# A change to a kernel

A Trainium2 kernel in raw Bass. Each change is traced through the code before it is run; then its result is given, and at the end why.

## The inputs

The reference program's inputs, by name, type and shape:

~~~text
x: float32 [16, 256, 512]
ctx_2048: float32 [16, 256, 512]
g_xattn: float32 [2]
g_ffn: float32 [2]
L0_xattn_ssm_kernel: float32 [32, 512]
L0_xattn_D: float32 [32]
L0_ffn_sim_matrix: float32 [512, 32]
L0_ffn_gates: float32 [32]
L0_ffn_w_q: float32 [32, 64, 512]
L0_ffn_w_k: float32 [32, 64, 512]
L0_ffn_w_v: float32 [32, 64, 512]
L0_ffn_o_weights: float32 [32, 64, 512]
L1_ffn_w_router: float32 [512, 8]
L1_ffn_w_fc: float32 [8, 512, 512]
L1_ffn_w_proj: float32 [8, 512, 512]
~~~

## The kernel

This version passes the check below. Parts that the changes do not touch are left out, as marked.

~~~python
import numpy as np
from contextlib import ExitStack
import concourse.bass as bass
from concourse import mybir
F32 = mybir.dt.float32
F32R = mybir.dt.float32r
I32 = mybir.dt.int32
U32 = mybir.dt.uint32
ALU = mybir.AluOpType
ACT = mybir.ActivationFunctionType
AX = mybir.AxisListType
P = 128
B, T, C = 16, 256, 512
# ... lines 14 to 21 left out
HQ, HR = 4, EH // 4
# ... lines 23 to 33 left out
class Chain:
    def __init__(self, sem, eng):
        self.sem, self.eng, self.n = sem, eng, 0
# ... lines 37 to 40 left out
    def wait(self, count=None):
        self.eng.wait_ge(self.sem, self.n if count is None else count)
# ... lines 43 to 45 left out
    def restart(self):
        self.wait()
        self.eng.sem_clear(self.sem)
# ... lines 49 to 52 left out
def _build(nc, a, out, whole):
# ... lines 54 to 89 left out
    earlier = sb(whole, "earlier7", [P, P])
# ... lines 91 to 105 left out
    def load_keys(sp, j, u):
        for n, src in enumerate((KHu, KLu, KHu)):
            sp.dma_start(ks[u][n * HD1:(n + 1) * HD1], src[j]).then_inc(s_ld[u], 16)
    def load_queries(sp, j, u):
        for n, src in enumerate((QHu, QHu, QLu)):
            sp.dma_start(qs[u][n * HD1:(n + 1) * HD1], src[j]).then_inc(s_ld[u], 16)
    def first_operands(sp, to, parts, signal, lo, hi):
        for n, src in enumerate(parts):
# ... lines 114 to 119 left out
    with ExitStack() as era1:
# ... lines 121 to 154 left out
        with ExitStack() as st:
# ... lines 156 to 171 left out
            def after(signal, eng, n):
                if n > 0:
                    eng.wait_ge(signal, n)
# ... lines 175 to 195 left out
            def _(dve):
                def look(n):
                    for g, (lo, hi) in enumerate(LOADS1):
# ... lines 199 to 243 left out
            def _(pool):
# ... lines 245 to 257 left out
                for g, (lo, hi) in enumerate(SETS):
# ... lines 259 to 263 left out
            def _(act):
# ... lines 265 to 282 left out
                for g, (lo, hi) in enumerate(SETS):
# ... lines 284 to 302 left out
        with ExitStack() as st:
# ... lines 304 to 335 left out
            def _(pool):
                m = CB * B8
                def turned(h, half):
                    for part, (lo, hi) in enumerate(PARTS):
# ... lines 340 to 359 left out
            def _(act):
# ... lines 361 to 365 left out
                def keep(h, half):
                    for part, (lo, hi) in enumerate(PARTS):
# ... lines 368 to 384 left out
            def _(pe):
                pe.sem_inc(s_y, 4)
                pe.sem_inc(s_tt, 4)
                with pe.Fori(0, H0 // 2) as i:
# ... lines 389 to 409 left out
            def _(dve):
# ... lines 411 to 448 left out
                with dve.Fori(0, H0 // 2) as i:
# ... lines 450 to 454 left out
        with ExitStack() as st:
# ... lines 456 to 462 left out
            ROUND = [2 * (2 * p + w) + th for p in ORDER for th in range(TH) for w in range(2)]
            SEEN = UNITS - 12
            LATE = sorted(ROUND[SEEN:])
# ... lines 466 to 471 left out
            spread = ap(room, 0, [[E0, UNITS], [1, E0]])
# ... lines 473 to 476 left out
            member = sb(st, "member3", [P, B])
# ... lines 478 to 494 left out
            ones = sb(st, "ones4", [P, B])
# ... lines 496 to 506 left out
            RB = sb(st, "RB", [P, HQ * B])
# ... lines 508 to 512 left out
            p_o = [[pk[2 + i][w * HQ * B:(w + 1) * HQ * B, :] for w in range(2)] for i in range(2)]
            pc = pk[4:6]
            py = [pk[6:8], pk[0:2], pk[2:4]]
            (s_con, s_in4, s_act, s_e0, s_ot, s_t1, s_x1, s_bn, s_mv, s_t2, s_ev, s_gs, s_rs, s_srm, s_ctr, s_dve, s_pe,
             s_sr, s_rm, s_rb, s_wp, s_wd, s_wp2, s_wa, s_hold, s_back, s_pc, s_cb, s_py, s_q, s_ql, s_part, s_sum) = [
                sem(n + "_3", st) for n in (
                    "s_con", "s_in4", "s_act", "s_e0", "s_ot", "s_t1", "s_x1", "s_bn", "s_mv", "s_t2", "s_ev", "s_gs", "s_rs",
# ... lines 520 to 525 left out
            CONS = 4 + HQ
# ... lines 527 to 536 left out
            def after(signal, eng, count):
                if count > 0:
                    eng.wait_ge(signal, count)
            @block.sync
            def _(sp):
                sp.dma_start(sim, a["sim"].rearrange("(k p) e -> p k e", p=P)).then_inc(s_in4, 16)
                sp.dma_start(eg, a["eg"].partition_broadcast(B)).then_inc(s_in4, 16)
                for n in range(HR // GR):
                    for hq in range(HQ):
                        sp.dma_start(WV[hq * E0:(hq + 1) * E0, n * GR:(n + 1) * GR, :],
                                     a["w_v"][:, hq * HR + n * GR:hq * HR + (n + 1) * GR, :]).then_inc(s_wvo[n], 16)
                for n, b in enumerate(HELD):
# ... lines 549 to 552 left out
                for n in range(HR // GR):
                    sp.wait_ge(s_wvo[n], 16 * HQ)
                    for hq in range(HQ):
                        sp.dma_start(WOin[hq * E0:(hq + 1) * E0, n * GR:(n + 1) * GR],
                                     a["w_o"][:, hq * HR + n * GR:hq * HR + (n + 1) * GR, :]).then_inc(s_wvo[n], 16)
                for n in range(HR // GR):
                    sp.wait_ge(s_wa, (n + 1) * GP)
                    for w in range(2):
                        for hq in range(HQ):
                            lo = hq * HR + n * GR + w
                            sp.dma_start(WO[:, lo:lo + GR - 1:2, :],
                                         WOS[(w * HQ + hq) * B:(w * HQ + hq + 1) * B, n]).then_inc(s_wst, 16)
                sp.wait_ge(s_wst, 16 * 2 * HQ * HR // GR)
                def load(s):
                    p = ORDER[s]
                    after(s_py, sp, 2 * TH * (s - 3))
                    sp.dma_start(wo[s % 4], WO[2 * p:2 * p + 2].rearrange("b h c -> (b h) c")).then_inc(s_w[s % 4], 16)
                def store(b):
                    sp.wait_ge(s_ql, b + 1)
                    for part, to in ((qh, QH), (ql, QL)):
                        sp.dma_start(to[b].rearrange("(th p) c -> p th c", p=P), part[b]).then_inc(s_kept, 16)
                for s in range(4):
                    load(s)
                sp.wait_ge(s_wp2, HRP)
                for n, b in enumerate(HELD):
                    sp.dma_start(rows_of(b), X1[n].rearrange("(th p) c -> p th c", p=P)).then_inc(s_back, 16)
                for s in range(PAIRSB):
                    if s + 4 < PAIRSB:
                        load(s + 4)
                store(0)
                sp.wait_ge(s_pc, 2 * PAIRSB)
                first_operands(sp, ks, (KHu, KLu, KHu), s_ld[0], 0, 1)
                first_operands(sp, ks, (KHu, KLu, KHu), s_rest, 1, NH)
                sp.wait_ge(s_kept, 32)
                first_operands(sp, qs, (QHu, QHu, QLu), s_ld[0], 0, 1)
                first_operands(sp, qs, (QHu, QHu, QLu), s_rest, 1, NH)
            @block.gpsimd
            def _(pool):
                def take(j):
                    after(s_t1, pool, j - 2)
                    pool.tensor_copy(ot[j % 3].rearrange("p k (h j) -> p k h j", j=HD0), turned(j)).then_inc(s_ot, 1)
                def newton(n, of, lo, hi, to):
                    steps = Chain(s_rs, pool)
                    steps.n = STEPS * n
                    r, w = guess[:, lo:hi], work[:, lo:hi]
                    pool.wait_ge(s_gs, 2 * n + 2)
                    steps.link(pool.tensor_scalar(w, mv[of][:, lo:hi, 1], EPS, None, ALU.add))
                    steps.link(pool.tensor_tensor(w, w, r, ALU.mult))
                    steps.link(pool.tensor_tensor(w, w, r, ALU.mult))
                    steps.link(pool.tensor_scalar(w, w, -0.5, 1.5, ALU.mult, ALU.add))
                    steps.link(pool.tensor_tensor(to, r, w, ALU.mult))
                    return steps
                def first(q):
                    lo, hi = GROUPS3[q]
                    steps = newton(q, 0, lo, hi, rstd[:, lo:hi])
                    steps.inc(pool.tensor_copy(ap(spread, lo * E0 + lo // 4, [[4 * E0 + 1, (hi - lo) // 4], [E0, 4]]),
                                               ap(rstd, lo, [[4, (hi - lo) // 4], [1, 4]])))
                    steps.link(pool.tensor_scalar(gr[:, lo:hi], rstd[:, lo:hi], gates[:, 2:3], None, ALU.mult))
                def next_roots():
                    n = 2 * TH
                    steps = newton(LAST + 1, 1, 0, n, root_of[:, 0:n])
                    steps.link(pool.tensor_tensor(shift_of[:, 0:n], mv[1][:, 0:n, 0], root_of[:, 0:n], ALU.mult))
# ... lines 615 to 632 stand in the diff
                first(LAST - 1)
                def add_row(n):
                    j = ROUND[2 * n + 1]
                    pool.wait_ge(s_part, n + 1)
                    if j // TH in HELD:
                        pool.wait_ge(s_back, 16 * len(HELD))
                    pool.tensor_tensor(row(j), row(j), part[n % 4], ALU.add).then_inc(s_sum, 1)
                for s in range(PAIRSB):
                    for n in range(TH * s, TH * s + TH):
                        add_row(n)
                    if s == 2:
                        next_roots()
            @block.tensor
            def _(pe):
                def back(j):
                    pe.wait_ge(s_ot, j + 1)
                    after(s_x1, pe, j - 2)
                    for k in range(CB):
                        m = pe.transpose(px[j % 3][:, k * P:(k + 1) * P], ot[j % 3][:, k, :], ident)
                    m.then_inc(s_t1, 1)
                def forth(j):
                    pe.wait_ge(s_x1, j + 1)
                    after(s_ev, pe, j - 2)
                    for k in range(CB):
                        m = pe.transpose(ph[j % 3][:, k * P:(k + 1) * P], ap(XN, j * ROW + k * P, [[1, P]]), ident)
                    m.then_inc(s_t2, 1)
                def means(i):
                    q = [lo <= 4 * i < hi for lo, hi in GROUPS3].index(True)
                    pe.wait_ge(s_rs, STEPS * q + STEPS - 1)
                    for g in range(4):
                        m = pe.matmul(pS[g * E0:(g + 1) * E0, :], spread[:, 4 * i + g, :], row(4 * i + g),
                                      start=(i == 0), stop=(i == UNITS // 4 - 1))
                    m.then_inc(s_srm, 1)
                def affinity_norms():
                    pe.wait_ge(s_e0, 1)
                    pe.wait_ge(s_con, 4)
                    for k in range(CB):
                        m = pe.matmul(p_e, ones, sim2[:, k, :], start=(k == 0), stop=(k == CB - 1))
                    m.then_inc(s_pe, 1)
                def inner(s):
                    p = ORDER[s]
                    after(s_cb, pe, s - 1)
                    for k in range(CB):
                        for w in range(2):
                            b = 2 * p + w
                            m = pe.matmul(pc[s % 2][w * EH:(w + 1) * EH, 0:T].rearrange("p (h j) -> p h j", j=HD0),
                                          WM[:, b, k, :], columns_of(b, k), start=(k == 0), stop=(k == CB - 1))
                            if k == CB - 1:
                                m.then_inc(s_pc, 1)
                def outer(s):
                    pe.wait_ge(s_cb, s + 1)
                    pe.wait_ge(s_w[s % 4], 16 * (s // 4) + 16)
                    for th in range(TH):
                        n = TH * s + th
                        after(s_x1, pe, UNITS + n - 2 if n > 2 else 0)
                        after(s_part, pe, n - 2)
                        for w in range(2):
# ... lines 690 to 704 left out
                for k in range(CB):
                    m = pe.matmul(p_srt[:, k * B:(k + 1) * B], mid[:, k * P:(k + 1) * P], member, start=True, stop=True)
# ... lines 707 to 710 left out
                for k in range(CB):
                    m = pe.matmul(p_n, sr2[:, k, :], ones[:, 0:1], start=(k == 0), stop=(k == CB - 1))
# ... lines 713 to 716 left out
                for g in range(HQ):
# ... lines 718 to 723 left out
                for i in range(HRP):
                    if i % GP == 0:
                        pe.wait_ge(s_wvo[i // GP], 2 * 16 * HQ)
                    after(s_wa, pe, i - 1)
                    for w in range(2):
                        m = pe.matmul(p_o[i % 2][w], RB, WOin[:, 2 * i + w, :], start=True, stop=True)
                    m.then_inc(s_wp2, 1)
                for r in range(HR):
                    if r >= 4 and r % 2 == 0:
                        pe.wait_ge(s_wd, r - 2)
                    for k in range(CB):
                        m = pe.matmul(p_v[r // 2 % 2][:, 4 * (r % 2) + k, :], WV[:, r, k * P:(k + 1) * P], RB, start=True, stop=True)
# ... lines 736 to 747 left out
            def _(dve):
# ... lines 749 to 755 left out
                def last_roots():
# ... lines 757 to 768 left out
                    steps.inc(dve.tensor_copy(ap(spread, lo * E0 + lo // 4, [[4 * E0 + 1, (hi - lo) // 4], [E0, 4]]),
# ... lines 770 to 819 left out
                dve.wait_ge(s_con, CONS)
# ... lines 821 to 836 left out
                for g in range(HQ):
                    chain.inc(dve.tensor_copy(RB[g * E0:(g + 1) * E0, g * B:(g + 1) * B], p_rm[g * E0:(g + 1) * E0, :]))
                chain.wait()
                dve.sem_inc(s_rb, 1)
                for r in range(HR):
                    dve.wait_ge(s_wp, r // 2 + 1)
                    dve.tensor_copy(ap(WM, r, [[EH, CB], [HR, HQ], [CB * EH, B]]),
                                    p_v[r // 2 % 2][:, 4 * (r % 2):4 * (r % 2) + 4, :].rearrange("p k (q b) -> p k q b", q=HQ)
# ... lines 845 to 874 left out
            def _(act):
# ... lines 876 to 879 left out
                def weights(n):
                    r = n % HR
                    act.wait_ge(s_act, 1 + n)
                    if n < HR:
                        act.wait_ge(s_wvo[r // GR], 16 * HQ)
# ... lines 885 to 897 left out
                for j in range(UNITS):
# ... lines 899 to 901 left out
                    for g, (lo, hi) in enumerate(GROUPS3):
# ... lines 903 to 948 left out
    s_con = sem("s_con")
# ... lines 950 to 953 left out
    ROOTED = 7
    SQUARE = 2 * NH * CB
    CONSTANTS = ROOTED + 9 + E1 + 1
# ... lines 957 to 975 left out
    with ExitStack() as st:
# ... lines 977 to 979 left out
        ones = sb(st, "ones6", [P, HD1])
# ... lines 981 to 983 left out
        s_late, s_late_root, s_second = [sem(n + "_6", st) for n in ("s_late", "s_late_root", "s_second")]
# ... lines 985 to 990 left out
        GROUPS = UNITS // G
        QUAD = 4
        QUADS = UNITS // QUAD
        CHUNKS = 2 * GROUPS
        PICKS = 2 * G
        EARLY = UNITS - 4
        xT = [ap(WP, n * C, [[1, QUAD * P]]) for n in range(2 * CB)]
        lgT = [WF[:, 7, i] for i in range(2)]
        eq = sb(st, "eq7", [P, G, E1])
        lg2 = sb(st, "lg27", [P, G, E1])
        which = sb(st, "which7", [P, GROUPS, 2, G, E1])
        taken = [sb(st, f"taken7{i}", [P, G, E1]) for i in range(2)]
        first, nextbest, mark, pm2 = (sb(st, n + "7", [P, G]) for n in ("first", "next", "mark", "pm2"))
        e2, gap, wgt = (sb(st, n + "7", [P, GROUPS, G]) for n in ("e2", "gap", "wgt"))
        more = sb(st, "more7", [P, E1])
        chosen = sb(st, "chosen7", [P, 2, G, E1])
        rank, high, inside, value, weight = (sb(st, n + "7", [P, GROUPS, 2, G]) for n in ("rank", "high", "inside", "value", "weight"))
        ranki = sb(st, "ranki7", [P, 2, G], I32)
        tile = sb(st, "tile7", [P, GROUPS * PICKS])
        numbers = sb(st, "numbers7", [P, UNITS + 1 + P])
        Ni = sb(st, "Ni7", [P, E1], I32)
        t8 = {n: sb(st, n + "_7t", [P, E1]) for n in ("nt", "incl", "base")}
        t88 = sb(st, "t88_7", [P, E1, E1])
        owner = sb(st, "owner7", [1, TILES9])
        fold = sb(st, "fold7", [P, E1])
        idm, padid, count = numbers[:, 0:UNITS], numbers[:, UNITS:UNITS + 1], numbers[:, UNITS + 1:]
        ROOM = GROUPS * PICKS * P
        R = [ap(XN, (c + 6) % CHUNKS * G * P, [[P, G], [1, P]]) for c in range(CHUNKS)]
        VW = [ap(XN, ROOM + n * G * 2 * TILES9, [[2 * TILES9, G], [TILES9, 2], [1, TILES9]]) for n in range(4)]
        Q = [ap(XN, ROOM + (8 + n) * G * TILES9, [[TILES9, G], [1, TILES9]]) for n in range(4)]
        chosen_all = ap(XN, ROOM + 12 * G * TILES9, [[E1, GROUPS * PICKS], [1, E1]])
        above = ap(XN, ROOM + 12 * G * TILES9 + GROUPS * PICKS * E1, [[E1, TILES9], [1, E1]])[0:1]
        def by_expert(bank):
            return bank[:, 0:G * E1].rearrange("p (n e) -> p n e", e=E1)
        pT = [pA[0][:, i] for i in range(2)]
        pLg = [pA[1][:, i] for i in range(2)]
        pM = [by_expert(pB[0]), by_expert(pB[2])]
        pP = by_expert(pB[1])
        pS = pO[:, 0:2 * TILES9].rearrange("p (v q) -> p v q", v=2)
        pN = pO[:, C - E1:]
        (s_t, s_ev, s_l, s_lg, s_m, s_gap, s_e2, s_took, s_pos, s_in, s_R, s_dve, s_cnt, s_Q, s_V, s_W, s_pl,
         s_slots) = [
            sem(n + "_7", st) for n in ("s_t", "s_ev", "s_l", "s_lg", "s_m", "s_gap", "s_e2", "s_took", "s_pos",
                                        "s_in", "s_R", "s_dve", "s_cnt", "s_Q", "s_V", "s_W", "s_pl", "s_slots")]
        xc, ys = ([ap(XN, (3 + 2 * n + i) * C, [[1, C]]) for i in range(2)] for n in range(2))
        hq = ap(XN, 7 * C, [[1, C]])
        pX, pH = ([bank[:, i] for i in range(2)] for bank in pA)
        pX = [bank.rearrange("p (k n) -> p k n", n=P) for bank in pX]
        pY = [pB[2], pO]
        s_xt, s_xc, s_h, s_hr, s_hq, s_low, s_w9, s_y, s_ys = [sem(n + "_9", st) for n in (
            "s_xt", "s_xc", "s_h", "s_hr", "s_hq", "s_low", "s_w", "s_y", "s_ys")]
        def after(signal, eng, n):
            if n > 0:
                eng.wait_ge(signal, n)
        block = st.enter_context(nc.Block())
        TRIP = 4
        TILES = NH * CB
# ... lines 1048 to 1055 stand in the diff
        LEAD = 5
        LOADS = 6
# ... lines 1058 to 1066 stand in the diff
                body(UNITS - TRIP + u, trips - 1, u)
        def exists(j):
            return not isinstance(j, int) or 0 <= j < UNITS
        def following(j, i, u, n=1):
            return j + n, i + (u + n) // TRIP, (u + n) % TRIP
        def place(s, h):
            return NH * s + h + (1 if NH * s + h >= SUM else 0)
        def made(j, n):
            if isinstance(j, int) and j == 0:
                return n + 1 if n < SUM else n
            return RING * j + n
        def wait(eng, signal, count):
            if not isinstance(count, int) or count > 0:
                eng.wait_ge(signal, count)
        def ahead(j, i, u, beat):
            n = 2 * LEAD + beat
            return following(j, i, u, 1 + n // TILES) + (n % TILES,)
        @block.sync
        def _(sp):
            def load(j, u):
                load_keys(sp, j, u)
                load_queries(sp, j, u)
            def store_query(j):
                sp.wait_ge(s_ql, j - 3)
                sp.dma_start(QHr[j], nexth).then_inc(s_qs, 16)
                sp.dma_start(QLr[j], nextl).then_inc(s_qs, 16)
            def load_values(j, u):
                sp.dma_start(vt[u], a["v_t"][j]).then_inc(s_v[u], 16)
            def store(j, u):
                sp.wait_ge(s_x3, j + 1)
                sp.dma_start(X3[j], ap(XN, j * ROW, [[1, C]])).then_inc(s_st[u], 16)
            def store_normed(j):
                sp.wait_ge(s_norm, j + 1)
                late = isinstance(j, int) and j >= EARLY
                sp.dma_start(XDu[j], ap(XN, j * ROW, [[1, C]])).then_inc(s_xe if late else s_xd, 16)
            def shift(j, u):
                sp.wait_ge(s_sp, 3 * j + 3)
                for n in range(P // HD1):
                    rows = qs[u][NS:NS + 2].rearrange("r h m -> r (h m)")
                    sp.dma_start(ap(rows, n * HD1, [[P, NH * CB], [1, HD1]]),
                                 ap(turned[n * SQUARE:(n + 1) * SQUARE], 0, [[HD1, 1], [1, HD1]])).then_inc(s_md, 16)
            def body(j, i, u):
                before, n = exists(j - 1), (u + TRIP - 1) % TRIP
                if exists(j + 3):
                    if before:
                        sp.wait_ge(s_b, TILES * j)
                        sp.sem_inc(s_go, 1)
                        sp.wait_ge(s_qs, 32 * j)
                    load(j + 3, n)
                if exists(j + 1):
                    shift(j + 1, (u + 1) % TRIP)
                if exists(j + 4):
                    store_query(j + 4)
                if exists(j - 2):
                    store(j - 2, (u + 2) % TRIP)
                if exists(j + 3):
                    if before:
                        sp.wait_ge(s_av, CB * j)
                    load_values(j + 3, n)
                if exists(j - 4):
                    store_normed(j - 4)
# ... lines 1128 to 1139 left out
            unit_loop(sp, body)
# ... lines 1141 to 1144 left out
            store(UNITS - 2, TRIP - 2)
            sp.wait_ge(s_b, TILES * UNITS)
            load_proj(4)
            store(UNITS - 1, TRIP - 1)
            for n, e in enumerate((5, 6, 7, 2, 3)):
# ... lines 1150 to 1163 left out
            sp.wait_ge(s_con, CONSTANTS)
            sp.dma_start(out["out"][B * T:], pad).then_inc(s_pad, 16)
            sp.dma_start(XD[B * T:], pad).then_inc(s_pad, 16)
            for u in range(TRIP):
                sp.wait_ge(s_st[u], 16 * UNITS // TRIP)
            sp.wait_ge(s_pad, 48)
        @block.gpsimd
        def _(pool):
            chain = Chain(s_con, pool)
            def rows_roots(lo, hi, signal, count=2):
                root, moved, w, rows = (v[:, lo:hi] for v in (root_of, shift_of, root_work, row_mv))
                pool.wait_ge(signal, count)
                chain.link(pool.tensor_scalar(w, rows[:, :, 1], EPS, None, ALU.add))
                chain.link(pool.tensor_tensor(w, w, root, ALU.mult))
                chain.link(pool.tensor_tensor(w, w, root, ALU.mult))
                chain.link(pool.tensor_scalar(w, w, -0.5, 1.5, ALU.mult, ALU.add))
                chain.link(pool.tensor_tensor(root, root, w, ALU.mult))
                chain.link(pool.tensor_tensor(moved, rows[:, :, 0], root, ALU.mult))
                chain.link(pool.tensor_scalar(moved, moved, -1.0, None, ALU.mult))
            pool.memset(wr, 0.0).then_inc(s_one, 1)
            pool.wait_ge(s_one, 1)
            pool.memset(ones, 1.0).then_inc(s_one, 1)
            def key_rows(u):
                pool.wait_ge(s_one, u + 2)
                pool.memset(ks[u][NS:P], 1.0).then_inc(s_one, 1)
            for u in range(2):
                key_rows(u)
            pool.wait_ge(s_one, 4)
            pool.wait_ge(s_second, 2)
            pool.tensor_tensor(second_low.bitcast(F32R), second, second_high, ALU.subtract).then_inc(s_second, 1)
            pool.wait_ge(s_second, 3)
            for u in range(2, 4):
                key_rows(u)
            pool.wait_ge(s_one, 6)
            def constants():
                chain.link(pool.memset(pad, 0.0))
                chain.link(pool.iota(numi[:, 0:UNITS], [[P, UNITS]], base=-B * T, channel_multiplier=1))
                chain.link(pool.iota(numi[:, UNITS:UNITS + 1], [[1, 1]], base=B * T, channel_multiplier=1))
                chain.link(pool.iota(numi[:, UNITS + 1:], [[1, P]], base=0, channel_multiplier=0))
                chain.link(pool.memset(earlier, 1.0))
                chain.link(pool.memset(every, 1.0))
                chain.link(pool.memset(upto, 1.0))
                chain.link(pool.affine_select(out=earlier.bitcast(F32R), in_=earlier, compare_op=ALU.is_gt, fill=0.0, base=0,
                                              pattern=[[1, P]], channel_multiplier=-1))
                chain.link(pool.affine_select(out=upto, in_=upto, compare_op=ALU.is_ge, fill=0.0, base=0,
                                              pattern=[[1, E1], [-1, E1]], channel_multiplier=0))
                for e in range(E1):
                    chain.link(pool.memset(power[:, e:e + 1], float(E1 - e)))
                chain.link(pool.memset(run[0], 0.0))
            def refine(j, u):
                pool.wait_ge(s_root, 2 * j + 4)
                r = guess[u]
                pool.sem_inc(s_go, 1)
                pool.tensor_scalar(work[u], mv[u][:, 1:2], EPS, r, ALU.add, ALU.mult).then_inc(s_rs, 1)
                pool.wait_ge(s_rs, 4 * j + 1)
                pool.sem_inc(s_go, 1)
                pool.tensor_scalar(work[u], work[u], r, -0.5, ALU.mult, ALU.mult).then_inc(s_rs, 1)
                pool.wait_ge(s_rs, 4 * j + 2)
                pool.sem_inc(s_go, 1)
                pool.tensor_scalar(rstd[u], work[u], 1.5, r, ALU.add, ALU.mult).then_inc(s_rs, 1)
                pool.wait_ge(s_rs, 4 * j + 3)
                pool.sem_inc(s_go, 1)
                pool.tensor_scalar(shift[u], mv[u][:, 0:1], rstd[u], -1.0, ALU.mult, ALU.mult).then_inc(s_rs, 1)
                pool.wait_ge(s_rs, 4 * j + 4)
            def add_row(j):
                pool.wait_ge(s_att, j + 1)
                row = ap(XN, j * ROW, [[1, C]])
                pool.tensor_tensor(row, row, att, ALU.add).then_inc(s_x3, 1)
                pool.wait_ge(s_x3, j + 1)
            def query_low(j):
                pool.wait_ge(s_q, 2 * j - 6)
                pool.wait_ge(s_sp, 3 * (j - 3) + 3)
                pool.sem_inc(s_go, 1)
# ... lines 1237 to 1245 stand in the diff
                wait(pool, s_sum, 2 * j - 1)
                for n in range(2):
                    pool.tensor_tensor(part_sum[:, 2 * n:2 * n + 2], pt[0][:, 2 * n:2 * n + 2], pt[1][:, 2 * n:2 * n + 2],
                                       ALU.add).then_inc(s_add, 1)
                    pool.wait_ge(s_add, 4 * j + n + 1)
                pool.wait_ge(s_exp, made(j, place(2, NH - 1)))
                for n in range(2):
                    pool.tensor_tensor(part_sum[:, 2 * n:2 * n + 2], part_sum[:, 2 * n:2 * n + 2], pt[2][:, 2 * n:2 * n + 2],
                                       ALU.add).then_inc(s_add, 1)
                    pool.wait_ge(s_add, 4 * j + n + 3)
                if exists(j - 1):
                    add_row(j - 1)
            rows_roots(2 * TH, LATE[0], s_root)
            constants()
            unit_loop(pool, body)
            add_row(UNITS - 1)
            for u in range(TRIP):
                refine(UNITS - TRIP + u, u)
            def weights():
                pool.wait_ge(s_gap, GROUPS + 1)
                chain.link(pool.tensor_scalar(weight[:, :, 0], wgt, gates[:, 3:4], None, ALU.mult))
                chain.link(pool.tensor_tensor(weight[:, :, 1], weight[:, :, 0], e2, ALU.mult))
                pool.sem_inc(s_gap, 1)
            weights()
            pool.wait_ge(s_slots, 2)
            pool.wait_ge(s_xd, 16 * EARLY)
            pool.wait_ge(s_xe, 16 * TRIP)
            pool.wait_ge(s_pad, 48)
            for j in range(3):
                gather(pool, j)
            for j in range(TILES9):
                if j + 3 < TILES9:
                    after(s_xt, pool, j + 1)
                    gather(pool, j + 3)
                pool.wait_ge(s_ys, j + 1)
                after(s_added, pool, 16 * j)
                pool.indirect_dma_start(out=out["out"], out_offset=bass.IndirectOffsetOnAxis(ap=slots[:, j:j + 1], axis=0),
                                        in_=ys[j % 2], in_offset=None, compute_op=ALU.add).then_inc(s_added, 16)
            pool.wait_ge(s_added, 16 * TILES9)
        @block.tensor
        def _(pe):
            def score(j, i, u, t):
                if not exists(j):
                    return
                n, half = t // 2, t % 2
                if isinstance(j, int) and j == 0 and t == CB:
                    pe.wait_ge(s_rest, 16 * LOADS)
                elif t == 0:
                    pe.wait_ge(s_ld[u], 16 * LOADS * i + 16 * LOADS)
                if half == 0:
                    wait(pe, s_red, DUOS * j + n - 1)
                h, m0 = t // CB, t % CB * P
                m = pe.matmul(pA[n % 2][:, half, :], qs[u][0:NS, h, m0:m0 + P].bitcast(F32R), ks[u][0:NS, h, :].bitcast(F32R),
                              start=True, stop=True)
                if half:
                    m.then_inc(s_a, 1)
# ... lines 1302 to 1320 left out
            def sums(j, to):
                pe.wait_ge(s_add, 4 * j + 4)
                pe.wait_ge(s_exp, made(j, place(CB - 1, NH - 1)))
                for rows, last in ((part_sum, False), (pt[CB - 1], True)):
                    for h in range(NH):
                        m = pe.matmul(to[h * HD1:(h + 1) * HD1, :], ones, rows[:, h, :], start=not last, stop=last)
                    m.then_inc(s_sum, 1)
            def body(j, i, u):
                before = following(j, i, u, -1)
                for beat in range(TILES):
                    if beat in EARLY_AT:
                        score(*ahead(j, i, u, beat))
                    if beat == SUM and exists(j - 1):
                        pe.wait_ge(s_exp, made(j, SUM - 3))
                        sums(j - 1, pB[SUM % 3])
                    second(j, u, beat // NH, beat % NH)
                    if beat not in EARLY_AT:
                        score(*ahead(j, i, u, beat))
                    if beat == 3 and exists(j - 1):
                        values(*before, 2)
                    if beat == 11 and exists(j - 1):
                        values(*before, 3)
                    if beat == 15:
                        values(j, i, u, 0)
                        values(j, i, u, 1)
# ... lines 1346 to 1356 left out
            unit_loop(pe, body)
            values(UNITS - 1, UNITS // TRIP - 1, TRIP - 1, 2)
            values(UNITS - 1, UNITS // TRIP - 1, TRIP - 1, 3)
# ... lines 1360 to 1399 left out
            pe.wait_ge(s_con, CONSTANTS)
# ... lines 1401 to 1441 left out
                        m = pe.matmul(pH[j % 2][:, b * P:(b + 1) * P], fc[j % 2][:, k * C + b * P:k * C + b * P + P], xc[j % 2][:, k * P:(k + 1) * P],
                                      start=(k == 0), stop=(k == CB - 1))
                if hi == CB:
                    m.then_inc(s_h, 1)
            def down(j):
                pe.wait_ge(s_low, 2 * j + 2)
                after(s_ys, pe, j - 1)
                for k in range(CB):
                    rows = slice(k * P, (k + 1) * P)
                    weights = slice(k * C, (k + 1) * C)
                    for n, (picks, proj) in enumerate(((hh, wph[j % 2]), (hh, wpl), (hl, wph[j % 2]))):
                        m = pe.matmul(pY[j % 2], picks[j % 2][:, rows].bitcast(F32R), proj[:, weights].bitcast(F32R),
                                      start=(k == 0 and n == 0), stop=(k == CB - 1 and n == 2))
                m.then_inc(s_y, 1)
            stir(pe, idle, 20)
            across(0)
            up(0, 0, 2)
            across(1)
            up(0, 2, CB)
            for j in range(TILES9):
                if j + 1 < TILES9:
                    up(j + 1)
                if j + 2 < TILES9:
                    across(j + 2)
                down(j)
        @block.scalar
        def _(act):
            act.preload_act_table_set("natural_log_exp_and_others")
            def logarithm(j, rows):
                act.wait_ge(s_sum, 2 * j + 2)
                wait(act, s_inv, j)
                act.activation(lns, rows, ACT.Ln).then_inc(s_exp, 1)
            def inverse(j):
                act.wait_ge(s_exp, made(j + 1, SUM) if exists(j + 1) else RING * UNITS)
                wait(act, s_att, j)
                act.activation(inv, lns, ACT.Exp, scale=-1.0).then_inc(s_inv, 1)
            def root(j, u, n):
                if n == 0:
                    act.wait_ge(s_mv, j + 1)
                    act.activation(lnv[u], mv[u][:, 1:2], ACT.Ln, bias=eps).then_inc(s_root, 1)
                else:
                    act.wait_ge(s_root, 2 * j + 3)
                    act.activation(guess[u], lnv[u], ACT.Exp, scale=-0.5).then_inc(s_root, 1)
            def norm(j, i, u):
                act.wait_ge(s_rs, 4 * j + 4)
                act.wait_ge(s_st[u], 16 * i + 16)
                row = ap(XN, j * ROW, [[1, C]])
                act.activation(row, row, ACT.Identity, scale=rstd[u], bias=shift[u]).then_inc(s_norm, 1)
            def query(j):
                wait(act, s_ql, j - 4)
                act.activation(nextq, ap(XN, j * ROW, [[1, C]]), ACT.Identity, scale=ap(root_of, j, [[1, 1]]),
                               bias=ap(shift_of, j, [[1, 1]])).then_inc(s_q, 1)
            def query_high(j):
                act.wait_ge(s_q, 2 * j - 7)
                wait(act, s_qs, 32 * j - 128)
                act.activation(nexth.bitcast(F32R), nextq, ACT.Copy).then_inc(s_q, 1)
# ... lines 1498 to 1504 stand in the diff
                    if s < CB - 1:
                        wait(act, s_add, 4 * j - 2 if s < 2 else 4 * j)
                    else:
                        wait(act, s_sum, 2 * j)
                    for h in range(NH):
                        k, n = NH * s + h, place(s, h)
                        act.wait_ge(s_b, TILES * j + k + 1)
                        act.activation(pt[s][:, h, :], pB[n % 3], ACT.Exp, scale=SCALE1).then_inc(s_exp, 1)
                        if k == 0 and exists(j + 4):
                            query_high(j + 4)
                        if k == 4 and exists(j - 4):
                            norm(j - 4, i - 1, u)
                        if k == SUM - 1 and exists(j - 1):
                            logarithm(j - 1, pB[SUM % 3])
                        if k == 10 and exists(j - 1):
                            inverse(j - 1)
# ... lines 1521 to 1530 stand in the diff
                act.activation(shift_of[:, lo:hi], row_mv[:, lo:hi, 1], ACT.Ln, bias=eps).then_inc(signal, 1)
                act.wait_ge(signal, made + 1)
                act.activation(root_of[:, lo:hi], shift_of[:, lo:hi], ACT.Exp, scale=-0.5).then_inc(signal, 1)
            for th in range(TH):
                n = TH + th
                e = act.activation(second[:, th, :], ap(XN, n * ROW, [[1, C]]), ACT.Identity,
                                   scale=root_of[:, n:n + 1], bias=shift_of[:, n:n + 1])
            e.then_inc(s_second, 1)
            act.wait_ge(s_second, 1)
            act.activation(second_high.bitcast(F32R), second, ACT.Copy).then_inc(s_second, 1)
            rows_roots(2 * TH, LATE[0], s_root)
            act.wait_ge(s_con, ROOTED)
            unit_loop(act, body)
            def columns(n):
                act.wait_ge(s_t, n + 1)
                after(s_l, act, n // CB - 1)
                act.activation(xT[n % (2 * CB)], pT[n % 2], ACT.Copy).then_inc(s_ev, 1)
            def logits(g):
                act.wait_ge(s_l, g + 1)
                after(s_m, act, g - 1)
                act.activation(lgT[g % 2], pLg[g % 2], ACT.Copy).then_inc(s_lg, 1)
            for n in range(CB):
                columns(n)
            logarithm(UNITS - 1, pB[2])
            inverse(UNITS - 1)
            for q in range(QUADS):
                if q + 1 < QUADS:
                    for n in range(CB):
                        columns(CB * (q + 1) + n)
                logits(q)
                if q < TRIP:
                    norm(EARLY + q, UNITS // TRIP - 1, q)
                if q + 1 < TRIP:
                    for n in range(2):
                        root(EARLY + q + 1, q + 1, n)
            act.wait_ge(s_gap, GROUPS)
            act.activation(e2, gap, ACT.Exp).then_inc(s_e2, 1)
            act.wait_ge(s_gap, GROUPS + 2)
            for c in range(CHUNKS):
                act.wait_ge(s_Q, c + 1)
                after(s_pl, act, c - 3)
                for n in range(G):
                    act.activation(VW[c % 4][:, n, 1, :], Q[c % 4][:, n, :], ACT.Copy,
                                   scale=ap(weight, c * G + n, [[1, 1]])).then_inc(s_W, 1)
            def fc_at(j):
                e = act.value_load(TEi[0:1, j:j + 1], min_val=0, max_val=(E1 - 1) * CB * C)
                after(s_h, act, j - 1)
                act.activation(fc[j % 2], ap(WF, e, [[1, CB * C]]), ACT.Copy).then_inc(s_w9, 1)
            def proj_high(j):
                e = act.value_load(TEi[0:1, j:j + 1], min_val=0, max_val=(E1 - 1) * CB * C)
                after(s_y, act, j - 1)
                act.activation(wph[j % 2].bitcast(F32R), ap(WP, e, [[1, CB * C]]), ACT.Copy).then_inc(s_w9, 1)
            def picks_above(j):
                act.wait_ge(s_h, j + 1)
                after(s_low, act, max(2 * j - 1, 2 * min(j, 1)))
                act.activation(hq, pH[j % 2], ACT.Relu).then_inc(s_hr, 1)
# ... lines 1587 to 1608 left out
        def _(dve):
# ... lines 1610 to 1648 left out
            def late_row(k):
                dve.bn_stats(late6[:, k, :], ap(XN, LATE[k] * ROW, [[1, C]])).then_inc(s_late, 1)
                dve.wait_ge(s_late, 2 * k + 1)
                dve.bn_aggr(row_mv[:, LATE[k], :], late6[:, k, :]).then_inc(s_late, 1)
            def body(j, i, u):
                for beat in range(1, TILES, 2):
                    to = ahead(j, i, u, beat)
                    reduce(*to[:3], to[3] // 2)
                    if isinstance(j, int) and LATE_AT.get((j, beat)) is not None:
                        late_row(LATE_AT[j, beat])
                    if beat == 3 and exists(j - 4):
                        refine(j - 4, u)
                    if beat == 15 and exists(j - 2):
                        measure(j - 2, (u + 2) % TRIP)
                    if beat == 11 and exists(j - 1):
                        scale(j - 1)
# ... lines 1665 to 1668 left out
            unit_loop(dve, body)
            chain = Chain(s_dve, dve)
            link, inc = chain.link, chain.inc
            def spread(view):
                return ap(view, 0, [[1, G], [0, E1]])
            levels = ap(power, 0, [[0, G], [1, E1]])
            def pick(g):
# ... lines 1676 to 1678 left out
                link(dve.tensor_tensor(eq, lg, spread(first), ALU.is_equal))
                link(dve.tensor_tensor(eq, eq, levels, ALU.mult))
                link(dve.tensor_reduce(mark, eq, op=ALU.max, axis=AX.X))
                link(dve.tensor_tensor(one, eq, spread(mark), ALU.is_equal))
# ... lines 1683 to 1685 left out
                link(dve.tensor_tensor(eq, lg2, spread(nextbest), ALU.is_equal))
# ... lines 1687 to 1689 left out
                link(dve.tensor_tensor(two, eq, spread(pm2), ALU.is_equal))
# ... lines 1691 to 1722 left out
                link(dve.tensor_tensor(t8["base"], t8["incl"], t8["nt"], ALU.subtract))
# ... lines 1724 to 1732 left out
            dve.wait_ge(s_con, CONSTANTS)
            link(dve.tensor_copy(numbers, numi))
            measure(UNITS - 2, TRIP - 2)
            scale(UNITS - 1)
            measure(UNITS - 1, TRIP - 1)
# ... lines 1738 to 1746 left out
            dve.wait_ge(s_xe, 16 * TRIP)
# ... lines 1748 to 1838 left out
~~~

## The check

Each version is built for the chip and then run in the instruction-level simulator with its race detector on. The run must end, and the outputs must be finite and agree with the reference within bounds. A version can fail by a data race, a semaphore race, a deadlock, NaN or inf, wrong values, a read of memory that it has not written, or a refusal by the build. The simulator fills memory that was never written with NaN and refuses most reads of bytes that still belong to an earlier tile.

## Change 1, to the kernel above

~~~diff
--- before.py
+++ after.py
@@ -615,18 +615,23 @@
                     steps.link(pool.tensor_scalar(shift_of[:, 0:n], shift_of[:, 0:n], -1.0, None, ALU.mult))
                 for j in range(3):
                     take(j)
-                pool.memset(spread, 0.0).then_inc(s_con, 1)
-                pool.memset(member, 0.0).then_inc(s_con, 1)
-                pool.memset(ones, 1.0).then_inc(s_con, 1)
-                pool.memset(RB, 0.0).then_inc(s_con, 1)
-                pool.wait_ge(s_con, 4)
-                for g in range(HQ):
+                def members(g):
                     rows = member[g * E0:(g + 1) * E0, :]
+                    pool.wait_ge(s_con, 4 + g)
                     pool.affine_select(out=rows, in_=rows, compare_op=ALU.not_equal, fill=1.0, base=g // 2,
                                        pattern=[[-1, B]], channel_multiplier=2).then_inc(s_con, 1)
-                    pool.wait_ge(s_con, 5 + g)
                 for j in range(3, UNITS):
                     take(j)
+                    if j == 4:
+                        pool.memset(spread, 0.0).then_inc(s_con, 1)
+                    if j == 6:
+                        pool.memset(member, 0.0).then_inc(s_con, 1)
+                        pool.memset(ones, 1.0).then_inc(s_con, 1)
+                        pool.memset(RB, 0.0).then_inc(s_con, 1)
+                    if 7 <= j < 7 + HQ:
+                        members(j - 7)
+                    if j == 12:
+                        pool.wait_ge(s_con, 4 + HQ)
                     for g, (lo, hi) in enumerate(GROUPS3):
                         if j == hi + 6:
                             first(g)
@@ -1048,8 +1053,7 @@
         SHIFTS = 16 * P // HD1
         DUOS = TILES // 2
         SUM = 7
-        LATE_AT = {at: k for k, at in enumerate([(0, 3), (0, 7), (0, 11), (0, 15), (1, 1), (1, 5), (1, 9), (1, 13),
-                                              (2, 1), (2, 5), (2, 9), (2, 13)])}
+        LATE_AT = {(n // 2, (5, 11)[n % 2]): n for n in range(len(LATE))}
         SOON = LATE[0] + 4
         RING = TILES + 1
         EARLY_AT = (3, 6, 7, 8, 10, 11, 13, 14, 15)
@@ -1058,9 +1062,9 @@
         QHr, QLr = (d.rearrange("b (th p) c -> (b th) p c", p=P) for d in (QH, QL))
         def unit_loop(eng, body):
             trips = UNITS // TRIP
-            for u in range(TRIP):
-                body(u, 0, u)
-            with eng.Fori(1, trips - 1) as i:
+            for j in range(2 * TRIP):
+                body(j, j // TRIP, j % TRIP)
+            with eng.Fori(2, trips - 1) as i:
                 for u in range(TRIP):
                     body(i * TRIP + u, i, u)
             for u in range(TRIP):
@@ -1237,9 +1241,9 @@
                 pool.tensor_tensor(nextl.bitcast(F32R), nextq, nexth, ALU.subtract).then_inc(s_ql, 1)
             def body(j, i, u):
                 if isinstance(j, int) and j == 3:
+                    rows_roots(LATE[0], SOON, s_late_root)
+                if isinstance(j, int) and j == 7:
                     rows_roots(SOON, UNITS, s_late_root, 4)
-                if isinstance(j, int) and j == 2:
-                    rows_roots(LATE[0], SOON, s_late_root)
                 if exists(j + 4):
                     query_low(j + 4)
                 pool.wait_ge(s_exp, made(j, place(1, NH - 1)))
@@ -1498,7 +1502,7 @@
             def body(j, i, u):
                 if exists(j + 4):
                     if not isinstance(j, int) or j >= TRIP:
-                        act.wait_ge(s_con, CONSTANTS + 2 * ROOTED)
+                        act.wait_ge(s_con, CONSTANTS + (ROOTED if isinstance(j, int) and j < 2 * TRIP else 2 * ROOTED))
                     query(j + 4)
                 for s in range(CB):
                     wait(act, s_av, CB * (j - 1) + s + 1)
@@ -1521,10 +1525,10 @@
                         if k == 15 and exists(j - 3):
                             root(j - 3, (u + 1) % TRIP, 0)
                             root(j - 3, (u + 1) % TRIP, 1)
-                        if k == 15 and isinstance(j, int) and j == 1:
+                        if k == 15 and isinstance(j, int) and j == 2:
                             act.wait_ge(s_late, 2 * 4)
                             rows_roots(LATE[0], SOON, s_late_root)
-                        if k == 15 and isinstance(j, int) and j == 2:
+                        if k == 15 and isinstance(j, int) and j == 6:
                             act.wait_ge(s_late, 2 * len(LATE))
                             rows_roots(SOON, UNITS, s_late_root, 2)
             def rows_roots(lo, hi, signal, made=0):
~~~

### Trace

1. The hunks, in order.
- Hunk 1 (Pool, phase 3): the memsets of `spread`, `member`, `ones`, `RB` and the `member` selects move into the `take` loop; touches `s_con`, `first(g)`.
- Hunk 2: `LATE_AT` becomes 12 entries at beats 5 and 11 of units 0..5; touches `late6`, `row_mv`, `s_late`.
- Hunk 3: `unit_loop` peels units 0..7, and `Fori` starts at trip 2.
- Hunk 4 (Pool): the late `rows_roots` calls move from j=2,3 to j=3,7; touches `root_of`, `shift_of`, `s_con`, `s_late_root`.
- Hunk 5 (Act): the `s_con` wait before `query(j + 4)` drops to `CONSTANTS + ROOTED` for j=4..7.
- Hunk 6 (Act): the late `rows_roots` calls move from j=1,2 to j=2,6.

2. Sizes. B=16, T=256, P=128 give TH=2 and UNITS=32, matching `XDu[j]` rows; trips=8. `SEEN = UNITS - 12` gives len(LATE)=12, equal to the 12 entries of the old table. `ORDER` is left out, so LATE[0] is not printed. The passing code uses `rows_roots(LATE[0], SOON, ...)` with `SOON = LATE[0] + 4` and `rows_roots(SOON, UNITS, ...)`; with this kernel's left-out `ORDER`, LATE is 8..19 and SOON=12. `beat == 15` gives TILES=16.

3. Hunk 1, counts on `s_con`. j=4 adds 1, j=6 adds 3 (total 4). j=7: `members(0)` waits 4, increments to 5. j=8 waits 5, gives 6. j=9 gives 7, j=10 gives 8. j=12 waits `4 + HQ` = 8 = CONS. Can the count 4 be reached by another set of increments? The first select is issued only after `pool.wait_ge(s_con, 4 + g)` with g=0, so 4 means exactly the four memsets. PE's `pe.wait_ge(s_con, 4)` and DVE's `dve.wait_ge(s_con, CONS)` keep their meaning. Each select waits for the previous one, which closes the chain.

4. Hunk 1, `spread`. Pool writes it at `take(4)` time and again in `first(q)` by `tensor_copy(ap(spread, ...))`. The Trainium skill, GPSIMD Engine Reference, states that consecutive Pool instructions are no barrier between cores. `first(g)` runs at `j == hi + 6`; `(hi - lo) // 4` makes hi at least 4, so j is at least 10. The wait for 4 at j=7 precedes it and closes the write-after-write. PE's `means` waits `s_rs` from `first`, hence also follows the memset. DVE's write in `last_roots` depends on lines that are left out. `spread` is a view of `room`; whether the later memset meets another user of `room` rests on lines that are left out.

5. Hunk 1, deadlock question: the memsets now sit behind `take(3..6)`, which wait `after(s_t1, pool, j - 2)`, i.e. PE's `back(0..4)`. If `affinity_norms` (waits `s_con` 4) stood before `back(4)` on PE, a cycle would form. The PE call order is left out; the printed `back` waits only on `s_ot` and `s_x1`.

6. Hunk 3. Peeled j=0..7 with (i,u) = (0,0)..(1,3); loop i=2..6 gives j=8..27; the tail gives 28..31. All 32 units appear once. For j=4..7, now integers, `exists(j - 4)` is true and `wait` skips only counts at or below 0, e.g. `wait(act, s_ql, j - 4)` for `query(8)` waits 4 as before. `late = isinstance(j, int) and j >= EARLY` is false for `store_normed(0..3)`. `made(j, n)` differs only at j=0. The static tests on j for 2, 3, 6, 7, and 0..5 in `LATE_AT` all lie in the peeled range.

7. Hunk 2. Keys: (0,5):0, (0,11):1, (1,5):2, (1,11):3, ... (5,5):10, (5,11):11. Beats run over `range(1, TILES, 2)`, so 5 and 11 are visited. Order is ascending in k, so `dve.wait_ge(s_late, 2 * k + 1)` follows its own `bn_stats`. Does `bn_stats(k)` risk meeting the count through `bn_aggr(k-1)`? The count 2k+1 needs all 2k earlier increments plus this one, since `bn_aggr(k)` is not yet issued. `s_late` is 8 after (1,11) and 24 after (5,11). `late_row(k)` reads XN row 8+k by unit 5; those rows are written by `add_row(8+k)` much later, which waits `s_att` from DVE's `scale`, after `late_row` on that engine by many waits.

8. Hunk 6. Act at j=2, k=15 waits `s_late` 8: rows 8..11 of `row_mv` written, matching [8,12). Ln and Exp take `s_late_root` to 2. At j=6 it waits 24, all rows, and takes `s_late_root` to 4, with the inner wait `made + 1` = 3. DVE reaches (1,11) and (5,11) one unit before Act needs them. DVE's `reduce` works on `ahead`, one unit or more forward, fed by PE scores. In the old code Act j=2 waited on DVE (2,13), a tighter coupling; the new waits point to an earlier DVE unit, whose needs from Act (`scale(j - 1)`, `inverse` at k=10) lie before the waiting point. No cycle arises.

9. Hunk 4. Pool at j=3 waits `s_late_root` 2, produced at the end of Act body 2. Act body 2 needs from Pool `s_add` 4·2−2=6 and 8 (Pool body 1), `s_ql` 2 for `query(6)` (`query_low(5)` in Pool body 1), and `norm` does not exist yet. All precede Pool body 3. Pool at j=7 waits 4, from the end of Act body 6. Act body 6 needs `s_add` up to 24 (Pool body 5), `s_ql` 6 (`query_low(9)`, body 5) and `s_con` from j=3. PE's `sums(5)` needs `s_add` 24 too. Nothing there needs Pool body 7.

10. Hunk 5, counts on `s_con`. `rows_roots` has 7 links = ROOTED; `constants()` has 9 links, E1 memsets and 1, giving CONSTANTS. Pool j=3 brings CONSTANTS+7, j=7 brings CONSTANTS+14. Act j=4..7 waits CONSTANTS+7, met at Pool body 3, which depends only on Act body 2 and Pool body 2 (`s_exp` from Act body 2). Act j≥8 waits CONSTANTS+14, met at the start of Pool body 7, which follows Pool body 6, needing Act body 6 only. The old wait at j=4 would have formed a cycle; the new one avoids it.

11. Readers of `root_of`/`shift_of`. Columns 12..31 are first read from j=8 on, inside the loop behind CONSTANTS+14. Do Pool's writes at j=7 overlap Act's reads at j=7? Pool writes columns 12..31, Act reads column 11; the bytes are disjoint. In the loop the column is register-valued, from 12 up, and every such read follows the wait for the last link. Act's own writes of columns 12..31 at j=6 precede Pool's by `pool.wait_ge(signal, count)` with count 4. `root_work` slices [8,12) and [12,32) are disjoint. Later waits on CONSTANTS by SP, PE and DVE are unchanged, the first CONSTANTS increments coming from the same links.

12. Weighing. No printed line shows a race, an ambiguous count or a cycle. The open points are the left-out PE order of step 5 and the left-out users of `room` and `spread` of step 4. No buffer or operand form is added; only the unrolled code grows. The riskiest new access is the delayed `pool.memset(spread, 0.0)` against the copy in `first(g)`, closed by `pool.wait_ge(s_con, 4 + g)` at j=7; next is Pool's j=7 write of `root_of`, closed for readers by the CONSTANTS + 2·ROOTED wait. The version is expected to pass.

Verdict before the run: it passes the check (chance of passing: 77 in 100).

### Result

The version failed with a data race.

~~~text
RaceCondition: Serialization hazard (Pool instruction with Q7 core 2 reading SBUF partitions 32-47 then Pool instruction with Q7 core 0 reading SBUF partitions 32-47): the earlier instruction is Pool instruction #327 and engine Pool is only synchronized with Pool instructions through #326 when the current instruction issues; two Q7 cores both reading, or both writing, the same 16 SBUF partitions at the same time can corrupt data and hang the Pool engine (seen on trn2 hardware). Make the Pool engine wait for the earlier instruction's completion before it issues the current one.
Earlier instruction:
I-2226 :  PL TensorCopy wait:S[s_t1_3]>=6 out=[dt.float32@room3_set+3072:[[4096, 128], [1, 512]]] in=[dt.float32@QT_set+32:[[16384, 128], [64, 4], [512, 16], [1, 8]]]  update:S[s_ot_3]++1
Current instruction:
I-2228 :  PL TensorScalarAffineSelect out=[dt.float32@member3_set+512:[[16, 32], [1, 16]]] in=[R[Pool_val_1065353216_2229], dt.float32@member3_set+512:[[16, 32], [1, 16]]] base=0 pattern=[[-1, 16]] channel_multiplier=2 compare_op=AluOpType.not_equal fill_value=nan  update:S[s_con_3]++1
~~~

## Trying a fix

The earlier instruction, #327, is `take(8)`: its wait `s_t1` >= 6 is `after(s_t1, pool, j - 2)` at j=8. The current one is `members(1)`, since `member3_set+512` is row 32 of 16 columns. Pool cores are counted from the operand's start partition, so partitions 32-47 belong to core 2 in the full-height copy and to core 0 in the select. At g = 1, `pool.wait_ge(s_con, 4 + g)` covers Pool instructions only through the previous select, #326, and not the `take` after it. Placing `members(j - 7)` behind `take(j)` set this off. The same slip stands on the other side: `take(j + 1)` follows a select with g >= 1 without a wait, because the old `pool.wait_ge(s_con, 5 + g)` was dropped. A repair needs both waits: `s_ot` at 8 + g before each select, `s_con` at 5 + g after it. `members` serves all four groups.

~~~diff
--- before.py
+++ after.py
@@ -619,6 +619,8 @@
                     rows = member[g * E0:(g + 1) * E0, :]
                     pool.wait_ge(s_con, 4 + g)
+                    pool.wait_ge(s_ot, 8 + g)
                     pool.affine_select(out=rows, in_=rows, compare_op=ALU.not_equal, fill=1.0, base=g // 2,
                                        pattern=[[-1, B]], channel_multiplier=2).then_inc(s_con, 1)
+                    pool.wait_ge(s_con, 5 + g)
                 for j in range(3, UNITS):
                     take(j)
~~~

`take(j)` brings `s_ot` to j + 1, which is 8 + g at j = 7 + g, so each select starts after the copy has finished. The wait for 5 + g then holds the next `take` or `first` until the select is complete. Both waits count only Pool's own issued instructions, so they add no cycle. The remaining risk is a later fault hidden by this one, in the left-out users of `room` or in the hunks on the late rows. Chance of passing: 84 in 100.

The patched version passed the check.

The run confirms that the two waits remove the reported race and that no further fault shows in the simulator; the patched version was not run on a chip. It cures the fault and keeps every hunk, but the four selects no longer overlap their neighbouring `take` calls. "before each select" asks too much: with g = 0 the cores match, so both new waits are spare there, as is the printed wait at j=12.

## Why change 1 failed

The rule that decides the case comes from the message: two Q7 cores must not both read, or both write, the same 16 partitions at once, even where the tensors differ. The Trainium skill, GPSIMD Engine Reference, agrees that consecutive Pool instructions are no barrier.

Before the change the selects stood behind `pool.wait_ge(s_con, 4)`, issued after `take(2)` and the full-width memsets, and each had `pool.wait_ge(s_con, 5 + g)` behind it. On trn2 the overlap has been seen to corrupt data and hang the engine.

The trace in hindsight. Step 3 went wrong. It closed with "Each select waits for the previous one, which closes the chain", having checked only counts on `s_con`. The diff puts `take(j)` directly before `members(j - 7)`, and the next `take` comes after it; `take` increments `s_ot`, on which no wait stood there.

Step 1 did not record that the wait after each select was removed. Step 4 cited the missing barrier between cores but applied it only to `spread`, that is to shared bytes. `member[g * E0:(g + 1) * E0, :]` shows a start partition above 0 for g ≥ 1, so the fault could be seen in printed lines.

Step 12's "No printed line shows a race" is therefore false. The counts in step 3 recount correctly. Step 5 is off by one, with no bearing on the failure: `take(6)` waits `s_t1` for 4, which `back(0)` to `back(3)` supply, so the cycle it describes would need `affinity_norms` before `back(3)`, not `back(4)`.

To carry over. When a move makes Pool instructions neighbours, compare the start partitions of their operands. Where operands that both are read, or both are written, share partitions but give them to different cores, as a slice from partition 32 and a full-width operand do, check that a wait issued between the two covers the completion of the earlier one, even where the tensors differ. Check this on both sides of the moved instruction.
